# A change to a kernel

A Trainium2 kernel in raw Bass. Each change is traced through the code before it is run; then its result is given, and at the end why.

## The inputs

The reference program's inputs, by name, type and shape:

~~~text
x: float32 [2, 512, 128]
cond_1024: float32 [2, 128]
L0_cond_wi: float32 [128, 128]
L0_cond_ni: float32 [128]
L0_cond_wf: float32 [128, 128]
L0_cond_nf: float32 [128]
L0_cond_wg: float32 [128, 128]
L0_cond_ng: float32 [128]
L0_cond_wo: float32 [128, 128]
L0_cond_no_: float32 [128]
L0_cond_gn: float32 [128]
L0_cond_wm1: float32 [1024, 128]
L0_cond_nm1: float32 [128]
L0_cond_wm2: float32 [128, 512]
L0_cond_nm2: float32 [512]
L0_cond_wa0: float32 [128, 128]
L0_cond_na0: float32 [128]
L0_cond_wa1: float32 [1152, 128]
L0_cond_na1: float32 [128]
L0_cond_wa2: float32 [128, 576]
L0_cond_na2: float32 [576]
L0_cond_wa3: float32 [768, 128]
L0_cond_ba3: float32 [768]
L0_cond_na3: float32 [128]
L0_cond_wr: float32 [768]
L0_cond_wa4: float32 [768, 768]
L0_cond_ba4: float32 [768]
L0_cond_na4: float32 [768]
L1_cond_Wqkv: float32 [128, 384]
L1_cond_Wproj: float32 [128, 128]
L1_cond_bproj: float32 [128]
L1_cond_W1: float32 [128, 512]
L1_cond_b1: float32 [512]
L1_cond_W2: float32 [512, 128]
L1_cond_b2: float32 [128]
L1_cond_g1: float32 [128]
L1_cond_be1: float32 [128]
L1_cond_g2: float32 [128]
L1_cond_be2: float32 [128]
L1_cond_Wada: float32 [128, 768]
L1_cond_bada: float32 [768]
~~~

## The kernel

This version passes the check below. Parts that the changes do not touch are left out, as marked.

~~~python
from contextlib import ExitStack
import numpy as np
import concourse.bass as bass
import concourse.mybir as mybir
FP32 = mybir.dt.float32
BF16 = mybir.dt.bfloat16
ALU = mybir.AluOpType
ACT = mybir.ActivationFunctionType
AX = mybir.AxisListType
P = 128
B = 2
L = 512
D = 128
# ... lines 14 to 16 left out
MLP = 4 * D
# ... lines 18 to 32 left out
MW, MW_N = _spans(("wi", D), ("wf", D), ("wg", D), ("wo", D), ("wm1", 2 * MLP), ("wm2", MLP))
LW, LW_N = _spans(("Wada", OUT6), ("Wqkv", 3 * D), ("Wproj", D), ("W1", MLP), ("W2", MLP), ("Wqk0", 2 * D))
CR, CR_N = _spans(("c", D), ("na0", D), ("na1", D), ("na2", ADAC * P), ("na3", D), ("sel", 2 * P))
BR, BR_N = _spans(("ni", D), ("nf", D), ("ng", D), ("gn", D), ("no", D), ("nm1", D), ("nm2", MLP),
                  ("ba4", OUT6), ("bproj", D), ("b2", D))
# ... lines 38 to 44 left out
WCOUNT = {"wa0": D * D, "wa1": 2 * ADA * D, "wa2": D * ADA, "wa3": OUT6 * D, "wi": D * D, "wf": D * D,
          "wg": D * D, "wo": D * D, "wm1": 2 * MLP * D, "wm2": D * MLP, "wa4": OUT6 * OUT6}
# ... lines 47 to 86 left out
SEMAPHORES = [
    "atT_pe", "atT_ready", "at_pe", "attn_ready", "biased", "c_gate", "c_mean", "c_sq", "c_sum", "c_mx", "c_mxb", "s3_pe", "c_mm", "c_q", "c_root", "c_row",
    "c_scale", "c_ssq", "c_tr", "c_xq", "consts_set", "dve_seq", "fT_pe", "fT_ready", "g_ready",
    "gate_pe", "gated", "gelu_ready", "h_ready", "half_ready", "hrow_pe", "inv_ready", "ld_bcast", "ld_col",
    "ld_const", "ld_l1", "ld_masks", "s3_diag", "ld_mainw", "ld_rows", "ld_x", "ln_bias", "ln_root", "xhat_mid", "ln_var", "low_ready", "m_dq", "m_mean", "m_mm",
    "m_q", "m_q_act", "m_root", "m_ssq", "m_tr", "m_xq", "main_magic", "main_ready", "main_rounded", "masks_ready",
    "minv_ready", "mod_copied", "mod_pe", "mod_ready", "mx_ready", "niT_pe", "ni_ready", "nm_copied", "nm_hi", "nm_left", "nm_mid", "nm_ready", "o_ready",
    "p_ready", "par_ready", "part0", "part1", "part2", "pr_pe", "prod_ready", "pv_pe", "pv_ready", "qk_pe",
# ... lines 95 to 99 left out
def build(nc, x, cond_w, wa4, cond_rows, main_w, l1_w, bcast_rows, cols, rows1, consts, out):
    with ExitStack() as ctx:
        def allocator(stack):
            return lambda name, shape, dt=FP32: stack.enter_context(nc.sbuf_tensor(name, shape, dt))
        ps = ctx.enter_context(nc.psum_tensor("ps", [P, 8 * 512], FP32))
        def bank(i, n=1):
            return ps[:, i * 512:(i + n) * 512]
# ... lines 107 to 112 left out
        lw = sb("lw", [P, LW_N])
# ... lines 114 to 126 left out
        wproj_g = sb("wproj_g", [P, B, D])
        bproj_g = sb("bproj_g", [P, B, D])
        w2_g = sb("w2_g", [P, B, MLP])
        b2_g = sb("b2_g", [P, B, D])
# ... lines 131 to 161 left out
        gates = mt("gates", [P, 2, B, D])
# ... lines 163 to 193 left out
        sg = [[lt(f"sg{b}{i}", [P, MLP]) for i in range(2)] for b in range(B)]
        prod = [[lt(f"prod{b}{i}", [P, MLP]) for i in range(2)] for b in range(B)]
        uh = [lt(f"uh{b}", [P, NT, MLP]) for b in range(B)]
        xh = [lt(f"xh{b}", [P, MLP // P, L], BF16) for b in range(B)]
# ... lines 198 to 205 left out
        S = {n: ctx.enter_context(nc.semaphore(n)) for n in SEMAPHORES}
# ... lines 207 to 210 left out
        ident = k_f[:, slice(*KC["ident"])]
        ident_b = k_b[:, slice(*KC["ident"])]
        def k_of(name, rows):
            return k_b[rows, slice(*KC[name])]
        def half_rows(j, n=ROWS):
            first = j // 2 * ROWS
            return slice(first, first + n)
        def slot_head(g, j):
            return g * 2 + j % 2
        def tok(t, n=D):
            return slice(t * n, (t + 1) * n)
        def tiles(b):
            return slice(b * NT, (b + 1) * NT)
        def over_tiles(v):
            return v.unsqueeze(1).to_broadcast([P, NT, v.shape[-1]])
        def brow_of(name):
            return brow[:, slice(*BR[name])]
# ... lines 228 to 245 left out
        def over_chunks(v):
            return v.unsqueeze(1).to_broadcast([P, OC, B])
        def ccol_of(name):
            return ccol[:, slice(*CC[name])]
# ... lines 250 to 262 left out
        def _(sp):
            sp.dma_start(crow[:, :], cond_rows).then_inc(S["ld_rows"], 16)
            for i, name in enumerate(("wa0", "wa1", "wa2", "wa3")):
                sp.dma_start(cw[:, slice(*CW[name])], cond_w[:, slice(*CW[name])]).then_inc(ld_cw[i], 16)
# ... lines 267 to 274 left out
                             wa4[:, half * i * OUT6:half * (i + 1) * OUT6].rearrange("p (c n) -> p c n", n=OUT6)
                             ).then_inc(ld_w4[i], 16)
            sp.dma_start(mw[:, :], main_w).then_inc(S["ld_mainw"], 16)
            sp.dma_start(brow[:, :], bcast_rows.to_broadcast([P, BR_N])).then_inc(S["ld_bcast"], 16)
            sp.dma_start(row1[:, :], rows1).then_inc(S["ld_l1"], 16)
            sp.dma_start(lw[:, :], l1_w).then_inc(S["ld_l1"], 16)
            z = KC["kone"][1]
            sp.dma_start(k_f[:, z:], consts[:, z:]).then_inc(S["ld_masks"], 16)
            sp.wait_ge(S["stack_init"], B)
            stack_parts(sp, 0, 0)
            for n in range(B * NG):
                b, g = divmod(n, NG)
                sp.wait_ge(S["nm_copied"], n + 1)
                for half in range(2):
                    sp.dma_start(QS[b][half * ROWS + SROWS:half * ROWS + XROWS, 2 * g:2 * g + 2, :],
                                 nmT[n % 2][half * 3 * HG // 2:(half + 1) * 3 * HG // 2, :]
                                 ).then_inc(nm_stacked[n % 2], 16)
                if n < 2:
                    stack_parts(sp, 1, 0, ((0,), (1, 2))[n])
            for b in range(B):
                sp.wait_ge(S["y_ready"], b + 1)
                sp.dma_start(out[:, b * NT * D:(b + 1) * NT * D].rearrange("p (t d) -> p t d", d=D),
                             xs[:, tiles(b), :]).then_inc(S["stored"], 16)
            sp.wait_ge(S["stored"], 16 * B)
        @block.gpsimd
        def _(pool):
            nc.gpsimd.memset(ones[:, :], 1.0).then_inc(S["consts_set"], 1)
            nc.gpsimd.memset(mhalf[:, :], -0.5).then_inc(S["consts_set"], 1)
            nc.gpsimd.memset(cu[:, :], 0.0).then_inc(S["consts_set"], 1)
            for b in range(B):
                nc.gpsimd.memset(KS[b][:, :, :].bitcast(FP32), BF16_ONES).then_inc(S["stack_init"], 1)
            pool.wait_ge(S["consts_set"], 3)
            def root(r, v):
                return nc.gpsimd.tensor_tensor(r, v, mhalf[0:v.shape[0], 0:v.shape[-1]], ALU.pow)
            def low(dst, src, name):
                c = WCOL[name]
                nc.gpsimd.tensor_scalar(dst, src, whalf[:, 1, c:c + 1], None, ALU.is_lt).then_inc(S["low_ready"], 1)
            def c_root(n, k):
                pool.wait_ge(S["c_mean"], n + 1)
                root(cs_of(k, 2), cs_of(k, 1)).then_inc(S["c_root"], 1)
            c_root(0, 0)
            c_root(1, 1)
            pool.wait_ge(S["half_ready"], 3)
            pool.wait_ge(S["wa1_ready"], 1)
            a, z = CW["wa3"]
            low(cwq[:, a:z], cw[:, a:z], "wa3")
            c_root(2, 2)
            c_root(3, 3)
            for b, (mean, r) in enumerate(((M_RMS, R_RMS), (M_NA, R_NA))):
                pool.wait_ge(S["c_mean"], 4 + b + 1)
                root(colv_of(r), colv_of(mean)).then_inc(S["c_root"], 1)
                pool.wait_ge(S["ln_var"], b + 1)
                root(rstd[:, tiles(b)], veps[:, tiles(b)]).then_inc(S["ln_root"], 1)
            for stage in range(3):
# ... lines 329 to 349 stand in the diff
            for stage in range(3, 5):
                if stage == 3:
                    pool.wait_ge(S["mx_ready"], B + 1)
                    nc.gpsimd.tensor_tensor(u3[0][:, 0, :, :], mx[0][:, :, :], over_tiles(brow_of("nm1")), ALU.mult
                                            ).then_inc(S["ug_ready"], 1)
                if stage == 4:
                    for t in range(NT):
                        for b in range(B if t < NT - 1 else 1):
                            pool.wait_ge(S["prod_ready"], B * t + b + 1)
                            nc.gpsimd.tensor_tensor(uh[b][:, t, :], prod[b][t % 2][:, :], brow_of("nm2"), ALU.mult
                                                    ).then_inc(S["uh_raw"], 1)
# ... lines 361 to 366 stand in the diff
            pool.wait_ge(S["x2_ready"], B)
            pool.wait_ge(S["ln_root"], 3 * B)
            for b in range(B):
                nc.gpsimd.memset(V1[b][:, :, :, HD:HD + 1], 1.0).then_inc(S["v_ones"], 1)
                pool.wait_ge(S["stack_init"], B)
                stack_parts(pool, b, 1)
            pool.wait_ge(S["gated"], 4 * B)
            pool.wait_ge(S["xhat_ready"], B)
            for b in range(B):
                nc.gpsimd.tensor_tensor(xs[:, tiles(b), :], xs[:, tiles(b), :], over_tiles(bproj_g[:, b, :]), ALU.add
                                        ).then_inc(S["biased"], 1)
            def split_maxima(n):
                nm = negmax[n % 2][:, :, :].rearrange("p t (a h) -> p t a h", a=2)
                left = nmrest[:, :, :].rearrange("p t (a h) -> p t a h", a=2)
                pt = nmpart[n % 2]
                pool.wait_ge(S["s_used"], len(S_ITEMS) * (n + 1))
                nc.gpsimd.tensor_copy(pt[:, :, :, 0, :], nm).then_inc(S["nm_hi"], 1)
                pool.wait_ge(S["nm_hi"], n + 1)
                nc.gpsimd.tensor_tensor(left, nm, pt[:, :, :, 0, :], ALU.subtract).then_inc(S["nm_left"], 1)
                pool.wait_ge(S["nm_left"], n + 1)
                nc.gpsimd.tensor_copy(pt[:, :, :, 1, :], left).then_inc(S["nm_mid"], 1)
                pool.wait_ge(S["nm_mid"], n + 1)
                nc.gpsimd.tensor_tensor(pt[:, :, :, 2, :], left, pt[:, :, :, 1, :], ALU.subtract
                                        ).then_inc(S["nm_ready"], 1)
            for n in range(N_GROUPS):
                split_maxima(n)
            for b in range(B):
                pool.wait_ge(S["ln_var"], 3 * B + b + 1)
                root(rstd[:, tiles(b)], veps[:, tiles(b)]).then_inc(S["ln_root"], 1)
                pool.wait_ge(S["xhat_ready"], B + b + 1)
                nc.gpsimd.tensor_tensor(xs[:, tiles(b), :], xs[:, tiles(b), :], over_tiles(b2_g[:, b, :]), ALU.add
                                        ).then_inc(S["biased"], 1)
        @block.scalar
        def _(act):
            def magnitudes(src, name, c=0):
                nc.scalar.activation(junk[:, 0:src.shape[-1]], src, ACT.Abs,
                                     accum_out=wsum[:, WCOL[name] + c:WCOL[name] + c + 1]
                                     ).then_inc(S["wsum_ready"], 1)
            def load_table(fn, i):
                nc.scalar.activation(unused[:, i:i + 1], ones[:, 0:1], fn)
            act.wait_ge(S["consts_set"], 3)
            act.wait_ge(S["ld_rows"], 16)
            nc.scalar.activation(cy[:, 0:D], crow_of("c"), ACT.Silu).then_inc(S["silu_c"], 1)
            act.wait_ge(S["ld_col"], 16)
            nc.scalar.activation(scT[:, :], ccol[:, slice(*CC["cT"])], ACT.Silu).then_inc(S["silu_c"], 1)
            act.wait_ge(S["silu_c"], 1)
            nc.scalar.activation(junk[0:B, 0:D], cy[:, 0:D], ACT.Square, accum_out=cs_of(0, 0)).then_inc(S["c_ssq"], 1)
            for i, name in enumerate(("wa0", "wa1", "wa2", "wa3")):
                act.wait_ge(ld_cw[i], 16)
                act.wait_ge(S["c_ssq"], 1)
                if i:
                    act.wait_ge(S["wsum_ready"], i)
                magnitudes(cw[:, slice(*CW[name])], name)
            act.wait_ge(S["c_row"], 1)
# ... lines 421 to 425 left out
            wa1 = slice(*CW["wa1"])
            nc.scalar.activation(cw[:, wa1], cw[:, wa1], ACT.Copy, bias=MAGIC, scale=winv[:, 1:2]
                                 ).then_inc(S["wa1_magic"], 1)
            act.wait_ge(S["wa1_magic"], 1)
            nc.scalar.activation(cwq[:, wa1], cw[:, wa1], ACT.Copy, bias=-MAGIC).then_inc(S["wa1_rounded"], 1)
            act.wait_ge(S["wa2_inv"], 1)
            wa2 = slice(*CW["wa2"])
            nc.scalar.activation(cw[:, wa2], cw[:, wa2], ACT.Copy, bias=MAGIC, scale=winv[:, 2:3]
                                 ).then_inc(S["wa2_magic"], 1)
            act.wait_ge(S["wa2_magic"], 1)
            nc.scalar.activation(cwq[:, wa2], cw[:, wa2], ACT.Copy, bias=-MAGIC).then_inc(S["wa2_rounded"], 1)
# ... lines 437 to 460 left out
            for i, name in enumerate(MAIN[:4]):
                act.wait_ge(S["wsum_ready"], 10 + i)
                magnitudes(mw[:, slice(*MW[name])], name)
            def round4(c):
                nc.scalar.activation(w4[:, c, :], w4[:, c, :], ACT.Copy, bias=MAGIC, scale=winv[:, 10:11]
                                     ).then_inc(S["w4_magic"], 1)
                act.wait_ge(S["w4_magic"], c + 1)
                nc.scalar.activation(w4q[:, c, :], w4[:, c, :], ACT.Copy, bias=-MAGIC).then_inc(S["w4_rounded"], 1)
# ... lines 469 to 471 left out
            def centre(b, n, done):
                act.wait_ge(S["ln_bias"], n)
                for t in range(b * NT, b * NT + NT):
                    ins = nc.scalar.activation(xhat[:, t, :], xs[:, t, :], ACT.Identity, bias=nbias[:, t:t + 1],
                                               scale=rstd[:, t:t + 1])
                ins.then_inc(done, 1)
            def scale_main(first, end):
                for i in range(first, end):
                    a, z = MW[MAIN[i]]
                    c = WCOL[MAIN[i]]
                    act.wait_ge(S["inv_ready"], 2 if i < 4 else 3)
                    nc.scalar.activation(mw[:, a:z], mw[:, a:z], ACT.Copy, bias=MAGIC, scale=winv[:, c:c + 1]
                                         ).then_inc(S["main_magic"], 1)
            def round_main(first, end):
                for i in range(first, end):
                    a, z = MW[MAIN[i]]
                    act.wait_ge(S["main_magic"], i + 1)
                    nc.scalar.activation(mwq[:, a:z], mw[:, a:z], ACT.Copy, bias=-MAGIC).then_inc(S["main_rounded"], 1)
            ssqs = [0]
            def squares(src, b, stage, width=D, ts=range(NT)):
                ring = 4 if width == D else 2
                for t in ts:
                    old = ssqs[0] - (ring - 1 if width == D or ssqs[0] > 4 * B * NT else 0)
                    if old > 0:
                        act.wait_ge(S["m_ssq"], old)
                    at = ssqs[0] % ring * width
                    nc.scalar.activation(junk[:, at:at + width], src(t), ACT.Square,
                                         accum_out=ssq[b][:, stage, t:t + 1]).then_inc(S["m_ssq"], 1)
                    ssqs[0] += 1
            def to_columns(dst, src, n):
                act.wait_ge(S["m_tr"], n + 1)
                nc.scalar.activation(dst, src, ACT.Copy, bias=-MAGIC).then_inc(S["m_xq"], 1)
            def normed_squares(b):
                act.wait_ge(S["mx_ready"], b + 1)
                squares(lambda t: mx[b][:, t, :], b, 0)
            centre(0, 1, S["xhat_first"])
            scale_main(0, 4)
            round_main(0, 4)
            act.wait_ge(S["wsum_ready"], 14)
            normed_squares(0)
            centre(1, 2, S["xhat_first"])
            def gate(b, j):
                act.wait_ge(S["m_mm"], 3 * b + j + 1)
                act.wait_ge(S["m_dq"], b + 1)
                for t in range(NT):
                    ins = nc.scalar.activation(fg[b][:, j, t, :], bank(4 * b + (3, 0, 1)[j])[:, tok(t)], ACT.Sigmoid,
                                               scale=dq[b][:, j, t:t + 1])
                ins.then_inc(S["sig_ready"], 1)
            load_table(ACT.Sigmoid, 0)
            for b in range(B):
                act.wait_ge(S["minv_ready"], b + 1)
                for t in range(NT):
                    nc.scalar.activation(u3[b][:, 2, t, :], u3[b][:, 2, t, :], ACT.Copy, bias=MAGIC,
                                         scale=minv[b][:, 2, t:t + 1]).then_inc(S["m_q_act"], 1)
                for j in range(3):
                    to_columns(xq3[b][:, j, :], bank(4 * b + j), 3 * b + j)
                if b == 0:
                    normed_squares(1)
                gate(b, 1)
                gate(b, 0)
# ... lines 532 to 540 stand in the diff
            act.wait_ge(S["hrow_pe"], 1)
            squares(lambda t: bank(0)[:, tok(t)], 0, 1)
            act.wait_ge(S["masks_ready"], 1)
            act.wait_ge(S["picks_init"], 1)
            for i, parts in enumerate((Q_PART, K_PART)):
                for p in range(3):
                    slots = [s for s, q in enumerate(parts) if q == p]
                    step = slots[1] - slots[0] if len(slots) > 1 else 1
                    for half in range(2):
                        dst = picks[:, i, p, :, half * ROWS:(half + 1) * ROWS].rearrange("c h (s d) -> c h s d", d=HD)
                        src = ident_b[:, half * ROWS:half * ROWS + HP * HD].rearrange("c (d h) -> c h d", h=HP)
                        nc.scalar.activation(dst[:, :, slots[0]:slots[-1] + 1:step, :],
                                             src.unsqueeze(2).to_broadcast([P, HP, len(slots), HD]), ACT.Copy
                                             ).then_inc(S["picks_ready"], 1)
            act.wait_ge(S["m_ssq"], 3 * NT)
            for i in range(4, 6):
                act.wait_ge(S["wsum_ready"], 10 + i)
                magnitudes(mw[:, slice(*MW[MAIN[i]])], MAIN[i])
            act.wait_ge(S["wsum_ready"], 16)
            act.wait_ge(S["hrow_pe"], 2)
            squares(lambda t: bank(4)[:, tok(t)], 1, 1)
            act.wait_ge(S["o_ready"], 1)
            squares(lambda t: orow[0][:, t, :], 0, 2)
            scale_main(4, 6)
            act.wait_ge(S["o_ready"], 2)
            squares(lambda t: orow[1][:, t, :], 1, 2)
            def quantise(b, stage, dst):
                act.wait_ge(S["minv_ready"], B * (stage - 1) + b + 1)
                for t in range(NT // 2, NT):
                    nc.scalar.activation(dst[:, t, :], dst[:, t, :], ACT.Copy, bias=MAGIC,
                                         scale=minv[b][:, 0, t:t + 1]
                                         ).then_inc(S["uh_ready_act" if stage == 4 else "m_q_act"], 1)
            for b in range(B):
                quantise(b, 2, u3[b][:, 0, :, :])
# ... lines 575 to 582 stand in the diff
            def silu_gate(b, t):
                act.wait_ge(S["wm1_pe"], B * t + b + 1)
                act.wait_ge(S["m_dq"], B * 2 + b + 1)
                if t >= 2:
                    act.wait_ge(S["prod_ready"], B * (t - 2) + b + 1)
                nc.scalar.activation(sg[b][t % 2][:, :], bank(4 * b + 2 * (t % 2)), ACT.Silu,
                                     scale=dq[b][:, 0, t:t + 1]).then_inc(S["sg_ready"], 1)
            quantise(0, 3, u3[0][:, 0, :, :])
            to_columns(xq3[0][:, 1, :], bank(3), 8)
            quantise(1, 3, u3[1][:, 0, :, :])
            silu_gate(0, 0)
            to_columns(xq3[1][:, 1, :], bank(7), 9)
            silu_gate(1, 0)
            for t in range(1, NT + 1):
                for b in range(B):
                    if t < NT:
                        silu_gate(b, t)
                    if t >= 1:
                        act.wait_ge(S["prod_ready"], B * (t - 1) + b + 1)
                        squares(lambda t: prod[b][t % 2][:, :], b, 4, MLP, [t - 1])
            for b in range(B):
                quantise(b, 4, uh[b][:, :, :])
            for b in range(B):
                act.wait_ge(S["uhT_pe"], b + 1)
                for c in range(MLP // P // 2):
                    nc.scalar.activation(xh[b][:, c, :], bank(4 * b + c), ACT.Copy, bias=-MAGIC
                                         ).then_inc(S["xh_ready"], 1)
            def modulate_columns(b, i):
                act.wait_ge(S["xhatT_pe"], B * i + b + 1)
                src = bank((1, XHAT_BANKS[b])[i])
                nc.scalar.activation(xmT[b][:, :], src, ACT.Identity, bias=scol[:, i, b:b + 1],
                                     scale=gcol[:, i, b:b + 1]).then_inc(S["xmT_ready"], 1)
            def columns_of_attention(b):
                act.wait_ge(S["atT_pe"], b + 1)
                nc.scalar.activation(xmT[b][:, :], bank(ATT_BANKS[b]), ACT.Copy).then_inc(S["atT_ready"], 1)
            act.wait_ge(S["mod_ready"], 2)
            modulate_columns(0, 0)
            act.wait_ge(S["x2_ready"], B)
            act.wait_ge(S["stack_init"], B)
            def picked(g, low, i, n, bk):
                act.wait_ge(S["picked_pe"], n)
                if i == 0:
                    ins = nc.scalar.activation(QS[0][:, slot_head(g, low), :], bank(bk), ACT.Copy)
                else:
                    ins = nc.scalar.activation(KS[0][:, slot_head(g, low), :], bank(bk), ACT.Identity,
                                               bias=k_f[:, KC["kone"][0]:KC["kone"][1]])
                ins.then_inc(S["picked_act"], 1)
            def picked_second(v):
                low, i = divmod(v, 2)
                picked(1, low, i, 4 + v + 1, PICK_BANKS[v % 2])
            for b in range(B):
                for i in range(2):
                    act.wait_ge(S["qk_pe"], 2 * b + i + 1)
                    nc.scalar.activation(part[b][i][0][:, :], bank(2 + i), ACT.Copy,
                                         scale=QK_SCALE[i]).then_inc(S["part0"], 1)
                if b == 0:
                    centre(1, 2 * B + 1, S["xhat_ready"])
                if b == 1:
                    picked_second(0)
                for i in range(2):
                    act.wait_ge(S["rest_ready"], 2 * b + i + 1)
                    nc.scalar.activation(part[b][i][1][:, :], rest[b][i][:, :], ACT.Copy).then_inc(S["part1"], 1)
# ... lines 645 to 652 left out
                nc.scalar.activation(V1[b][:, :, :, 0:HD].rearrange("p t h d -> p (t h) d"),
                                     bank(0).rearrange("p (n d) -> p n d", d=HD), ACT.Copy
# ... lines 655 to 662 left out
            def copy_values(n):
# ... lines 664 to 666 left out
                nc.scalar.activation(pvs[n % 2][:, :], bank(PV_BANKS[n]), ACT.Copy).then_inc(S["pv_ready"], 1)
            def copy_maxima(n):
# ... lines 669 to 672 left out
                nc.scalar.activation(nmT[n % 2][:, :], bank(S_BANKS[k % 3])[0:3 * HG, 0:L // 2].bitcast(BF16), ACT.Copy
# ... lines 674 to 693 left out
            def gelu(b, cs=range(MLP // P)):
# ... lines 695 to 705 left out
        def _(dve):
# ... lines 707 to 717 left out
            def means(first, n, total, i):
                cols = slice(first, first + n)
# ... lines 720 to 730 left out
            def main_means(first, n, total, bk):
                cols = slice(first, first + n)
# ... lines 733 to 820 left out
            ternary(weights("wa0"), cw[:, slice(*CW["wa0"])], "wa0")
# ... lines 822 to 853 left out
            high(weights("wa3"), cw[:, slice(*CW["wa3"])], "wa3", 1)
# ... lines 855 to 891 left out
            then(V.tensor_tensor(gc[:, :, :], gc[:, :, :], ccol_of("wr").unsqueeze(2).to_broadcast([P, OC, B]), ALU.mult))
            V.tensor_tensor(sqc[:, 1, :, :], gc[:, :, :], gc[:, :, :], ALU.mult).then_inc(S["c_sq"], 1)
            then(V.tensor_tensor(uc[:, :, :], gc[:, :, :], ccol_of("na4").unsqueeze(2).to_broadcast([P, OC, B]), ALU.mult))
# ... lines 895 to 919 left out
            def parameters(b, i):
                cols = slice((0, 512)[i], (512, OUT6)[i])
                dve.wait_ge(S["c_mm"], 5 + 2 * b + i)
                then(V.scalar_tensor_tensor(par[:, b, cols], bank(PARAM_BANKS[b][i])[:, 0:cols.stop - cols.start], dq4[:, b:b + 1],
                                            brow_of("ba4")[:, cols], ALU.mult, ALU.add))
            def modulate(b, i):
                then(V.scalar_tensor_tensor(mx[b][:, :, :], par_of(b, i + 1), 1.0, xhat[:, tiles(b), :],
                                            ALU.add, ALU.mult))
                V.tensor_tensor(mx[b][:, :, :], mx[b][:, :, :], par_of(b, i), ALU.add).then_inc(S["mx_ready"], 1)
            def m_mean(b, stage, width=D, eps=1e-8):
                dve.wait_ge(S["m_ssq"], (B * stage + b + 1) * NT if width == D else B * NT * (stage + 1) - (B - 1 - b))
                V.tensor_scalar(vms[b][:, stage, :], ssq[b][:, stage, :], 1.0 / width, eps, ALU.mult, ALU.add
                                ).then_inc(S["m_mean"], 1)
            def m_steps(b, stage):
                n = 3 if stage == 0 else 1
                dve.wait_ge(S["m_root"], B * stage + b + 1)
                then(V.scalar_tensor_tensor(guard[b][:, :], vms[b][:, stage, :], CLIP / 127, rms[b][:, stage, :],
                                            ALU.mult, ALU.mult))
                then(V.scalar_tensor_tensor(stepq[b][:, 0:n, :], amax[b][:, 0:n, :], 1.0 / 127,
                                            guard[b][:, :].unsqueeze(1).to_broadcast([P, n, NT]),
                                            ALU.mult, ALU.max))
                ins = V.reciprocal(minv[b][:, 0:n, :], stepq[b][:, 0:n, :])
                n = B * (0, 0, 1, 2, 3)[stage] + b + 1
                ins.then_inc(S["minv_ready"], 1)
                dve.wait_ge(S["minv_ready"], n)
            def m_scales(b, stage, names):
                for j, name in enumerate(names):
                    ins = V.scalar_tensor_tensor(dq[b][:, j, :], stepq[b][:, j, :], mean_of(name), rms[b][:, stage, :],
# ... lines 948 to 950 left out
            def m_quantise(b, j, ts=range(NT)):
# ... lines 952 to 954 left out
                ins.then_inc(S["m_q"], 1)
            def main_clip(first, end):
                cols = slice(MW[MAIN[first]][0], MW[MAIN[end - 1]][1])
                dve.wait_ge(S["main_rounded"], end)
                V.tensor_scalar(mwq[:, cols], mwq[:, cols], -1.0, 1.0, ALU.max, ALU.min).then_inc(S["main_ready"], 1)
            for b in range(B):
# ... lines 961 to 965 left out
                dve.wait_ge(S["mx_ready"], b + 1)
                then(V.tensor_tensor(u3[b][:, :, :, :], mx[b][:, :, :].unsqueeze(1).to_broadcast([P, 3, NT, D]),
                                     brow[:, 0:3 * D].rearrange("p (j d) -> p j d", d=D).unsqueeze(2)
                                     .to_broadcast([P, 3, NT, D]), ALU.mult))
# ... lines 970 to 989 left out
            def output_gate(b):
                dve.wait_ge(S["sig_ready"], 3 * b + 3)
                silu(b, 2)
                V.tensor_tensor(fg[b][:, 2, :, :], fg[b][:, 2, :, :], over_tiles(brow_of("gn")), ALU.mult
# ... lines 994 to 999 left out
            def output_rows(b):
# ... lines 1001 to 1007 left out
                then(V.tensor_tensor(u3[b][:, 0, :, :], orow[b][:, :, :], over_tiles(brow_of("no")), ALU.mult))
# ... lines 1009 to 1032 left out
            def layer_columns():
                dve.wait_ge(S["mod_copied"], 1)
                then(V.tensor_tensor(modc[:, :, :], modraw[:, :].rearrange("p (i b) -> p i b", b=B),
                                     ccol[:, slice(*CC["bada"])].unsqueeze(2).to_broadcast([P, 4, B]), ALU.add))
# ... lines 1037 to 1064 left out
            for b in range(B):
                dve.wait_ge(S["xhat_mid"], b + 1)
# ... lines 1067 to 1071 left out
            dve.wait_ge(S["mx_ready"], 2 * B)
            then(V.tensor_tensor(u3[1][:, 0, :, :], mx[1][:, :, :], over_tiles(brow_of("nm1")), ALU.mult))
# ... lines 1074 to 1086 left out
            for t in range(NT):
                for b in range(B):
                    if t < NT:
# ... lines 1090 to 1094 left out
                        V.scalar_tensor_tensor(prod[b][t % 2][:, :], bank(4 * b + 2 * (t % 2) + 1),
                                               dq[b][:, 0, t:t + 1], sg[b][t % 2][:, :], ALU.mult, ALU.mult
                                               ).then_inc(S["prod_ready"], 1)
# ... lines 1098 to 1100 left out
            dve.wait_ge(S["prod_ready"], B * NT)
            then(V.tensor_tensor(uh[1][:, NT - 1, :], prod[1][(NT - 1) % 2][:, :], brow_of("nm2"), ALU.mult))
            gated_maximum(1, NT - 1)
            m_mean(0, 4, MLP)
            m_mean(1, 4, MLP)
# ... lines 1106 to 1114 left out
            def gated_copies(b):
                dve.wait_ge(S["uhT_pe"], b + 1)
                for c in range(MLP // P // 2, MLP // P):
# ... lines 1118 to 1156 left out
            def divide(n):
# ... lines 1158 to 1161 left out
                V.tensor_tensor(attn[b][:, :, g * HG * HD:(g + 1) * HG * HD].rearrange("p t (h d) -> p t h d", d=HD),
                                src[:, :, 0:HD].rearrange("p (t h) d -> p t h d", h=HG),
                                rden[n % 2][:, :, :].rearrange("p (t h) d -> p t h d", h=HG)
                                .to_broadcast([P, NT, HG, HD]), ALU.mult).then_inc(S["attn_ready"], 1)
# ... lines 1166 to 1198 left out
        def _(pe):
# ... lines 1200 to 1246 left out
                         sqc[:, i, :, :].rearrange("p c b -> p (c b)"), start=True, stop=True).then_inc(S["c_sum"], 1)
            column_sum(0)
            column_sum(1)
            pe.wait_ge(S["c_mx"], 1)
            for b in range(B):
                ins = T.matmul(bank(5)[:, tok(b)], colv[:, MX_P, b:b + 1].to_broadcast([P, P]),
                               ident, start=True, stop=True)
            ins.then_inc(S["c_mxb"], 1)
            pe.wait_ge(S["c_xq"], 5)
            def parameter_product(b, a):
                z = min(a + 512, OUT6)
                for c in range(OC):
                    pe.wait_ge(S["w4_ready"], c + 1)
                    ins = T.matmul(bank(PARAM_BANKS[b][a // 512])[:, 0:z - a], cxq[:, c, b:b + 1].to_broadcast([P, P]),
                                   w4q[:, c, a:z], start=(c == 0), stop=(c == OC - 1))
                ins.then_inc(S["c_mm"], 1)
            for b in range(B):
                parameter_product(b, 0)
                parameter_product(b, 512)
            def layer_shifts():
                pe.wait_ge(S["ld_l1"], 32)
                pe.wait_ge(S["silu_c"], 2)
                a = LW["Wada"][0]
                for i, j in enumerate((0, 1, 3, 4)):
                    ins = T.matmul(bank(4)[:, 16 + B * i:16 + B * (i + 1)], lw[:, a + j * D:a + (j + 1) * D], scT[:, :],
                                   start=True, stop=True)
                ins.then_inc(S["mod_pe"], 1)
            def layer_gates():
                a = LW["Wada"][0]
                g0 = R1["bgate"][0]
                pe.wait_ge(S["inv_ready"], 2)
                for i, j in enumerate((2, 5)):
                    for b in range(B):
                        dst = bank(7)[:, (2 * i + b) * D:(2 * i + b + 1) * D]
                        T.matmul(dst, scT[:, b:b + 1].to_broadcast([P, P]), lw[:, a + j * D:a + (j + 1) * D],
                                 start=True, stop=False)
                        ins = T.matmul(dst, ones[0:1, :], row1[:, g0 + i * D:g0 + (i + 1) * D], start=False, stop=True)
                ins.then_inc(S["gate_pe"], 1)
            def to_columns(dst, src, done):
                for t in range(NT):
                    ins = T.transpose(dst[:, tok(t)], src(t), ident)
                ins.then_inc(done, 1)
            def rows_product(b, dst, j, name, done):
                for t in range(NT):
                    ins = T.matmul(dst[:, tok(t)], xq3[b][:, j, tok(t)], weights(name), start=True, stop=True)
                ins.then_inc(done, 1)
            def idle_products(n, bk):
                for _ in range(n):
                    T.matmul(bank(bk).rearrange("p (r n) -> p r n", n=P), ident_b,
                             ident_b.unsqueeze(1).to_broadcast([P, NT, P]), start=True, stop=True)
            pe.wait_ge(S["masks_ready"], 1)
            def input_columns(b):
                pe.wait_ge(S["ni_ready"], b + 1)
                to_columns(bank(4 * b + 3), lambda t: orow[b][:, t, :], S["niT_pe"])
# ... lines 1301 to 1310 stand in the diff
                    else:
                        pe.wait_ge(S["m_q_act"], NT * (b + 1))
                    to_columns(bank(4 * b + j), lambda t: u3[b][:, j, t, :], S["m_tr"])
                pe.wait_ge(S["main_ready"], 1)
                if b:
                    input_columns(0)
                for j, name in enumerate(("wi", "wf", "wg")):
                    pe.wait_ge(S["m_xq"], 3 * b + j + 1)
# ... lines 1319 to 1331 stand in the diff
            pe.wait_ge(S["fT_ready"], 1)
            totals(8, 2, 16, 2)
            idle_products(8, 1)
            pe.wait_ge(S["o_ready"], 2)
            idle_products(8, 1)
            def output_columns(b):
                pe.wait_ge(S["m_q"], 4 + b + 1)
                pe.wait_ge(S["m_q_act"], B * NT + NT // 2 * (b + 1))
                to_columns(bank(4 * b + 1), lambda t: u3[b][:, 0, t, :], S["m_tr"])
            def output_product(b):
# ... lines 1342 to 1351 stand in the diff
            idle_products(8, 1)
            pe.wait_ge(S["mx_ready"], B + 1)
            idle_products(10, 1)
            pe.wait_ge(S["mx_ready"], B + 2)
            idle_products(12, 1)
            def gated_input(b):
                pe.wait_ge(S["m_q"], 6 + b + 1)
                pe.wait_ge(S["m_q_act"], B * NT + NT // 2 * (B + b + 1))
                to_columns(bank(4 * b + 3), lambda t: u3[b][:, 0, t, :], S["m_tr"])
# ... lines 1361 to 1366 stand in the diff
                    if t >= 2:
                        pe.wait_ge(S["prod_ready"], B * (t - 2) + b + 1)
                    for j in range(2):
                        ins = T.matmul(bank(4 * b + 2 * (t % 2) + j), xq3[b][:, 1, tok(t)],
                                       weights("wm1")[:, j * MLP:(j + 1) * MLP], start=True, stop=True)
                    ins.then_inc(S["wm1_pe"], 1)
            def gated_columns(b, ts):
                half = NT // 2
                for t in ts:
                    if t < half:
                        pe.wait_ge(S["uh_ready"], half * b + t + 1)
                    else:
                        pe.wait_ge(S["uh_ready_act"], half * b + t - half + 1)
                    for c in range(MLP // P):
                        ins = T.transpose(bank(4 * b + c)[:, tok(t)], uh[b][:, t, tok(c)], ident)
                if ts[-1] == NT - 1:
                    ins.then_inc(S["uhT_pe"], 1)
            def second_product(b):
                pe.wait_ge(S["xh_ready"], 2 * (b + 1))
                pe.wait_ge(S["xh_ready_dve"], 2 * (b + 1))
                for t in range(NT):
                    for c in range(MLP // P):
# ... lines 1389 to 1398 stand in the diff
            gated_columns(1, [2, 3])
            idle_products(11, 1)
            second_product(1)
            def pick(g, low, i, p, bk):
                pe.wait_ge((S["part0"], S["part1"], S["part2"])[p], i + 1)
                return T.matmul(bank(bk), picks[:, i, p, slot_head(g, low), :], part[0][i][p][:, :],
                                start=(p == 0), stop=(p == 2))
            def project_rows(b):
                pe.wait_ge(S["xmT_ready"], b + 1)
                a = LW[("Wqk0", "Wqkv")[b]][0]
                for i in range(2):
                    if b:
                        pe.wait_ge(S["rest_ready"], i + 1)
                    T.matmul(bank(2 + i), lw[:, a + i * D:a + (i + 1) * D], xmT[b][:, :],
                             start=True, stop=True).then_inc(S["qk_pe"], 1)
                a = LW["Wqkv"][0]
                if b:
                    pe.wait_ge(S["v_ready"], 1)
                for t in range(NT):
                    ins = T.matmul(bank(0)[:, tok(t)], xmT[b][:, tok(t)], lw[:, a + 2 * D:a + 3 * D],
                                   start=True, stop=True)
                ins.then_inc(S["v_pe"], 1)
            pe.wait_ge(S["xhat_ready"], 1)
            to_columns(bank(1), lambda t: xhat[:, t, :], S["xhatT_pe"])
            project_rows(0)
            pe.wait_ge(S["picks_ready"], 12)
            pe.wait_ge(S["masks_ready"], 2)
            pe.wait_ge(S["x2_ready"], B)
            for p in range(2):
                for low in range(2):
                    for i in range(2):
                        pick(0, low, i, p, 4 + 2 * low + i)
            pe.wait_ge(S["xhat_ready"], 2)
            to_columns(bank(1), lambda t: xhat[:, NT + t, :], S["xhatT_pe"])
            for low in range(2):
                for i in range(2):
                    pick(0, low, i, 2, 4 + 2 * low + i).then_inc(S["picked_pe"], 1)
            project_rows(1)
            def bank_free(k):
                if k >= 3 and USES[k - 3][1] == "maxima":
                    pe.wait_ge(S["nm_copied"], USES[k - 3][0] + 1)
                elif k >= 3:
                    pe.wait_ge(S["s_used"], SCORES[k - 3])
            def score_item(n, i):
                b, g = divmod(n, NG)
                k = NUMBER[n, i]
                qt, h0, nh = S_ITEMS[i]
                w = (qt + 1) * P
                bank_free(k)
                if i == 0 and n < PICKED:
                    pe.wait_ge(S["picked_act"], (2, 6)[n])
                    pe.wait_ge(S["picked_dve"], 2)
                elif i == 0:
                    pe.wait_ge(q_stacked[b], 32 * len(Q_PART))
# ... lines 1453 to 1519 left out
            def projection(b):
                pe.wait_ge(S["gated"], 4 * B)
                pe.wait_ge(S["atT_ready"], b + 1)
                for t in range(NT):
                    ins = T.matmul(bank(PROJ_BANKS[b])[:, tok(t)], xmT[b][:, tok(t)], wproj_g[:, b, :],
# ... lines 1525 to 1529 left out
            def up(b, cs):
                pe.wait_ge(S["xmT_ready"], B + b + 1)
                a = LW["W1"][0]
                for c in cs:
                    T.matmul(bank(W1_BANKS[b][c]), lw[:, a + c * P:a + (c + 1) * P], xmT[b][:, :],
                             start=True, stop=True).then_inc(S["w1_pe"], 1)
            def down(b, t, c, dst):
                pe.wait_ge(S["gelu_ready"], 4 * b + c + 1)
                return T.matmul(dst, hid[b][:, c * L + t * P:c * L + (t + 1) * P], w2_g[:, b, c * D:(c + 1) * D],
                                start=(c == 0), stop=(c == MLP // P - 1))
# ... lines 1540 to 1592 left out
            for t in range(NT):
                for c in range(MLP // P):
# ... lines 1595 to 1599 left out
            for c in range(MLP // P):
# ... lines 1601 to 1662 left out
~~~

## The check

Each version is built for the chip and then run in the instruction-level simulator with its race detector on. The run must end, and the outputs must be finite and agree with the reference within bounds. A version can fail by a data race, a semaphore race, a deadlock, NaN or inf, wrong values, a read of memory that it has not written, or a refusal by the build. The simulator fills memory that was never written with NaN and refuses most reads of bytes that still belong to an earlier tile. The race detector takes semaphore waits and drains, with what follows from them, as order. Queue order serves between TensorE's matmuls and transposes, except in the row-tile case below; on another engine it does not order a compute instruction's write after an earlier compute instruction's read, whatever the distance. It also counts as data races, when nothing orders them, two engines on one PSUM bank and 32-partition quadrant, reads included; two matmuls from different row tiles of one tiling mode into one bank and quadrant; and two Pool instructions in which different Q7 cores both read or both write the same 16 partitions, the cores being counted from each operand's start partition. A wait on an engine's compute instruction covers its earlier compute instructions. Most reads of SBUF or PSUM bytes last written under another tensor's name are refused, padding included.

## Change 1, to the kernel above

~~~diff
--- before.py
+++ after.py
@@ -329,21 +329,6 @@
                 for b in range(B):
                     pool.wait_ge(S["m_mean"], B * stage + b + 1)
                     root(rms[b][:, stage, :], vms[b][:, stage, :]).then_inc(S["m_root"], 1)
-                if stage == 0:
-                    pool.wait_ge(S["mod_copied"], 2)
-                    pool.wait_ge(S["m_q"], 4)
-                    for b in range(B):
-                        ga, gm = gates[:, 0, b, :], gates[:, 1, b, :]
-                        nc.gpsimd.tensor_tensor(wproj_g[:, b, :], lw[:, slice(*LW["Wproj"])], ga, ALU.mult
-                                                ).then_inc(S["gated"], 1)
-                        nc.gpsimd.tensor_tensor(bproj_g[:, b, :], brow_of("bproj"), ga, ALU.mult
-                                                ).then_inc(S["gated"], 1)
-                        nc.gpsimd.tensor_tensor(w2_g[:, b, :].rearrange("p (c n) -> p c n", n=D),
-                                                lw[:, slice(*LW["W2"])].rearrange("p (c n) -> p c n", n=D),
-                                                gm.unsqueeze(1).to_broadcast([P, MLP // P, D]), ALU.mult
-                                                ).then_inc(S["gated"], 1)
-                        nc.gpsimd.tensor_tensor(b2_g[:, b, :], brow_of("b2"), gm, ALU.mult
-                                                ).then_inc(S["gated"], 1)
             for b in range(B):
                 pool.wait_ge(S["ln_var"], B + b + 1)
                 root(rstd[:, tiles(b)], veps[:, tiles(b)]).then_inc(S["ln_root"], 1)
@@ -361,6 +346,20 @@
                 for b in range(B):
                     pool.wait_ge(S["m_mean"], B * stage + b + 1)
                     root(rms[b][:, stage, :], vms[b][:, stage, :]).then_inc(S["m_root"], 1)
+            pool.wait_ge(S["mod_copied"], 2)
+            pool.wait_ge(S["m_q"], 4)
+            for b in range(B):
+                ga, gm = gates[:, 0, b, :], gates[:, 1, b, :]
+                nc.gpsimd.tensor_tensor(wproj_g[:, b, :], lw[:, slice(*LW["Wproj"])], ga, ALU.mult
+                                        ).then_inc(S["gated"], 1)
+                nc.gpsimd.tensor_tensor(bproj_g[:, b, :], brow_of("bproj"), ga, ALU.mult
+                                        ).then_inc(S["gated"], 1)
+                nc.gpsimd.tensor_tensor(w2_g[:, b, :].rearrange("p (c n) -> p c n", n=D),
+                                        lw[:, slice(*LW["W2"])].rearrange("p (c n) -> p c n", n=D),
+                                        gm.unsqueeze(1).to_broadcast([P, MLP // P, D]), ALU.mult
+                                        ).then_inc(S["gated"], 1)
+                nc.gpsimd.tensor_tensor(b2_g[:, b, :], brow_of("b2"), gm, ALU.mult
+                                        ).then_inc(S["gated"], 1)
             for b in range(B):
                 pool.wait_ge(S["ln_var"], 2 * B + b + 1)
                 root(rstd[:, tiles(b)], veps[:, tiles(b)]).then_inc(S["ln_root"], 1)
@@ -532,9 +531,6 @@
                 if b == 0:
                     act.wait_ge(S["mod_pe"], 1)
                     nc.scalar.activation(modraw[:, :], bank(4)[:, 16:16 + 4 * B], ACT.Copy).then_inc(S["mod_copied"], 1)
-                    act.wait_ge(S["gate_pe"], 1)
-                    nc.scalar.activation(gates[:, :, :, :].rearrange("p i b d -> p (i b d)"), bank(7), ACT.Copy
-                                         ).then_inc(S["mod_copied"], 1)
                 gate(b, 2)
                 act.wait_ge(S["fT_pe"], b + 1)
                 nc.scalar.activation(fT[b][:, :], bank(4 * b + 2), ACT.Copy).then_inc(S["fT_ready"], 1)
@@ -575,8 +571,11 @@
                 to_columns(xq3[b][:, 0, :], bank(4 * b + 1), 6 + b)
             round_main(4, 6)
             load_table(ACT.Silu, 1)
-            for b in range(B):
-                centre(b, B + b + 1, S["xhat_mid"])
+            centre(0, B + 1, S["xhat_mid"])
+            act.wait_ge(S["gate_pe"], 1)
+            nc.scalar.activation(gates[:, :, :, :].rearrange("p i b d -> p (i b d)"), bank(7), ACT.Copy
+                                 ).then_inc(S["mod_copied"], 1)
+            centre(1, B + 2, S["xhat_mid"])
             for b in range(B):
                 act.wait_ge(S["mx_ready"], B + b + 1)
                 squares(lambda t: mx[b][:, t, :], b, 3)
@@ -1301,10 +1300,10 @@
             def scanned_rows(b):
                 pe.wait_ge(S["h_ready"], b + 1)
                 to_columns(bank(4 * b), lambda t: hT[b][:, tok(t)], S["hrow_pe"])
-            idle_products(11, 2)
+            idle_products(19, 2)
             for b in range(B):
                 if b:
-                    pe.wait_ge(S["mod_copied"], 2)
+                    pe.wait_ge(S["mod_copied"], 1)
                 for j in range(3):
                     if j < 2:
                         pe.wait_ge(S["m_q"], 2 * b + j + 1)
@@ -1319,13 +1318,14 @@
                     rows_product(b, bank(4 * b + (3, 0, 1)[j]), j, name, S["m_mm"])
                 if b == 0:
                     layer_shifts()
-                    layer_gates()
+                    pe.wait_ge(S["mx_ready"], 2)
+                    idle_products(10, 5)
                 pe.wait_ge(S["sig_ready"], 3 * b + 1)
                 to_columns(bank(4 * b + 2), lambda t: fg[b][:, 1, t, :], S["fT_pe"])
                 if b == 0:
-                    pe.wait_ge(S["mx_ready"], 2)
-                    idle_products(8, 5)
+                    idle_products(9, 5)
             scanned_rows(0)
+            idle_products(8, 4)
             input_columns(1)
             idle_products(8, 4)
             scanned_rows(1)
@@ -1342,10 +1342,12 @@
                 pe.wait_ge(S["m_xq"], 6 + b + 1)
                 rows_product(b, bank(4 * b + 2), 0, "wo", S["m_mm"])
             output_columns(0)
+            idle_products(3, 0)
             output_product(0)
             output_columns(1)
+            idle_products(3, 0)
             output_product(1)
-            idle_products(9, 1)
+            layer_gates()
             pe.wait_ge(S["ln_var"], B + 1)
             idle_products(10, 1)
             pe.wait_ge(S["ln_var"], B + 2)
@@ -1361,6 +1363,8 @@
             for t in range(NT):
                 for b in range(B):
                     if t == 0:
+                        if b:
+                            pe.wait_ge(S["mod_copied"], 2)
                         gated_input(b)
                         pe.wait_ge(S["m_xq"], 8 + b + 1)
                         pe.wait_ge(S["main_ready"], 2)
@@ -1389,10 +1393,12 @@
                         ins = T.matmul(bank(4 * b)[:, tok(t)], xh[b][:, c, tok(t)], weights("wm2", c),
                                        start=(c == 0), stop=(c == MLP // P - 1))
                 ins.then_inc(S["wm2_pe"], 1)
+            pe.wait_ge(S["prod_ready"], B * 2 + 1)
+            idle_products(16, 0)
             pe.wait_ge(S["prod_ready"], B * NT)
-            idle_products(10, 0)
+            idle_products(8, 0)
             pe.wait_ge(S["uh_raw"], B * NT - 1)
-            idle_products(6, 0)
+            idle_products(9, 0)
             gated_columns(0, [0, 1, 2, 3])
             gated_columns(1, [0, 1])
             second_product(0)
~~~

### Trace

1. The hunks, in order.
 - Pool: the block writing `wproj_g`, `bproj_g`, `w2_g`, `b2_g` leaves stage 0 and lands after stages 3 and 4. Its waits `mod_copied` 2 and `m_q` 4 go with it.
 - ACT: the bank 7 copy into `gates` (`gate_pe` 1, second `mod_copied`) moves between `centre(0, B + 1, ...)` and `centre(1, B + 2, ...)`.
 - PE head: 19 idle products on bank 2; `mod_copied` goes from 2 to 1 before b=1.
 - PE: `layer_gates()` moves after `output_product(1)`; `mx_ready` 2 is waited earlier; idles are added on banks 5 and 4, and on bank 0 between output steps.
 - PE: `mod_copied` 2 is waited before `gated_input(1)`.
 - PE: 16 idles on bank 0 after `prod_ready` 5; two later counts change.

2. Does ACT's new `gate_pe` wait close a cycle? `layer_gates` increments after `output_product(1)`, which needs `m_xq` 6+1+1 = 8. ACT supplies that in `to_columns(..., 6 + b)`, before `centre(0, B + 1)`. The functions's inputs were waited in `layer_shifts`: `ld_l1` 32 and `silu_c` 2. Its `inv_ready` 2 is already needed by `scale_main(0, 4)`. ACT first waits `ln_bias` 3, which follows `ln_var` 3 and Pool's root. Pool reaches that root without the gated block in front. PE waits for nothing from the new ACT copy before `layer_gates()`. No cycle appears.

3. Who holds bank 7 around its new write? For b=1, `rows_product` writes wi into bank 4+3 = 7. `gate(1, 0)` reads it, and `input_columns(1)` waits `ni_ready` 2 before rewriting it. The transposed input feeds the scan. `scanned_rows(1)` waits `h_ready` 2 and later PE waits `o_ready` 2, both before `layer_gates`. The scan's DVE lines are left out, but `h_ready` 2 is its result. Each of the four 128-column groups is `start=True` then `start=False`, finished before the next group starts. The Trainium skill's PSUM page says a start clears bits and not data, so the finished columns survive.

4. The next bank 7 write is `gated_input(1)`, transposing into 4+3 = 7. At t=0, b=1 it now follows `pe.wait_ge(S["mod_copied"], 2)`. At t=0, b=0 the writes go to banks 3, 0 and 1; b=1 products at t=0 use 4 and 5. The first wm1 product in bank 7 is at t=1, b=1, later in the queue. The ACT copy is ordered before all of it.

5. Does `mod_copied` 1 suffice before the b=1 front loop? Increment 1 is the `modraw` read of bank 4, increment 2 the `gates` read of bank 7. The loop writes banks 4, 5, 6 and then 7, while `gates` data is not in bank 7 yet. Bank 4 is the only one of the two pending. Both increments come from ACT in the same order as before, so `layer_columns`, waiting 1, still means `modraw`.

6. Can the earlier `mx_ready` 2 wait hang? ACT runs `normed_squares(1)`, waiting `mx_ready` 2, ahead of `gate(0, 1)`. Thus `sig_ready` 1, which PE already required before the fT transposes, implied `mx_ready` 2. The moved wait asks nothing newer. The idle writes of bank 5 now precede `sig_ready` 1. Could a DVE parameter or mean read of bank 5 still be running? `main_ready` 1 lies behind the first main inverses, and `mx_ready` 2 behind the modulation of b=1. PARAM_BANKS and the calls are left out. The same guard preceded the old bank 5 idles, but `sig_ready` 1 also covered DVE through `m_dq` 1, so this retains a little doubt.

7. The new `idle_products(8, 4)` sits before `input_columns(1)`. Bank 4 for b=1 holds wf, since `(3, 0, 1)[1]` is 0. `gate(1, 1)` is its reader and gives `sig_ready` 3+1 = 4, waited before the b=1 fT transposes. The earlier bank 4 read by `to_columns` is `m_xq` 4, waited before that product. fT transposes `fg[b][:, 1]` straight from the sigmoid, so no DVE multiply of bank 4 is needed. That closes on `pe.wait_ge(S["sig_ready"], 3 * b + 1)`.

8. The three idles on bank 0 after `output_columns(0)`: the last contents are the scanned rows of b=0. ACT's squares of bank 0 are counts 9 to 12 of `m_ssq`. Quantising for `m_q` 5 descends from the stage 2 mean, which waits `m_ssq` (4+1)*4 = 20. DVE's output rows precede `o_ready`, and PE waited `o_ready` 2. Both readers are finished; the second triple adds no reader.

9. The 16 late idles on bank 0: the last wm1 product there is t=2, b=0. ACT reads bank 0 into `sg`, DVE multiplies with it and gives `prod_ready` 2*2+0+1 = 5. The new wait is `B * 2 + 1` = 5. Products at t=3, b=0 use banks 2 and 3. The idle data is later overwritten by `gated_columns(0, ...)`. This is ordered exactly, without one count to spare.

10. Removing Pool's early waits: did they protect the `rstd` rewrite after `ln_var` 3? `mod_copied` 2 used to put ACT's first `centre` reads before it. Now Pool has passed stage 0, `m_mean` 2, which DVE gives after `m_ssq` 8. ACT's eighth square follows `centre(1, 2, S["xhat_first"])`, and a wait covers the engine's earlier instructions. The WAR is closed. The moved block keeps both of its own waits.

11. `gated` 8 is waited for by Pool itself and `projection`; `down` reads `w2_g` later in PE's queue. `gates` is read-only on Pool and all operands are SBUF, legal there; the bank 7 read stays on ACT. But does the later `gates` read outlive its bytes? `gates` comes from `mt`, while `sg`, `prod`, `uh`, `xh` come from `lt`. If `lt` reuses `mt` space, ACT's `sg` writes would strike `gates` before Pool reads. The stack lines are left out, so no overlap is shown. Attention tensors written after `xhat_ready` follow `ln_root` 5, an instruction Pool now issues after the block, so that wait covers the reads.

12. Waiting counts: `gated` still reaches 8, `mod_copied` 2, `gate_pe` 1. Pool's delayed block needs `mod_copied` 2, given well before stage 3 squares, so the later root of `rstd` is reached.

13. No printed line yields a certain fault. The riskiest shown access is the bank 7 rewrite in `gated_input(1)`, closed by `pe.wait_ge(S["mod_copied"], 2)`. What remains is the unseen placement of `gates` against the `lt` tensors and the bank 5 parameter reads; either would give a race or a refused read. The forecast is a pass.

Verdict before the run: it passes the check (chance of passing: 70 in 100).

### Result

The version passed the check. It also gave the right result on a Trainium2 chip.

## Why change 1 passed

A near version failed with a data race:

~~~text
PsumBankConflict: PSUM bank conflict (core 0): PE WRITE(ps) and the earlier Activation READ(ps) both use PSUM bank 4, partitions 0-31, and nothing orders them: the earlier instruction is Activation instruction #78 and engine PE is only synchronized with Activation instructions through #73.
Prior Instruction I-479 : ACT Activation wait:S[mod_pe]>=1 out=[dt.float32@modraw_set:[[8, 128], [1, 8]]] in=[dt.float32@ps_set+2064:[[4096, 128], [1, 8]], 0, 1, 0] func=ActivationFunctionType.Copy  update:S[mod_copied]++1
[cut]
~~~

From that version to this one:

~~~diff
--- before.py
+++ after.py
@@ -1303,4 +1303,6 @@
             idle_products(19, 2)
             for b in range(B):
+                if b:
+                    pe.wait_ge(S["mod_copied"], 1)
                 for j in range(3):
                     if j < 2:
~~~

A place shown to break easily is PSUM bank 4. `layer_shifts()` writes columns 16 to 23 there and ACT copies them to `modraw`. In the b=1 trip, PE's first `to_columns(bank(4 * b + j), ...)` then writes bank 4. The kept line is `pe.wait_ge(S["mod_copied"], 1)`. Its first increment is the `modraw` copy, while the second, as before, is the `gates` copy of bank 7, which now comes much later.

The near version differs only by lacking that wait, and its message names the PE write and the ACT read of bank 4. The read offset 2064 is 4 * 512 + 16. ACT issues `gate(0, 1)`, `gate(0, 0)`, then the copy, and PE's b=0 wait `sig_ready` 1 reaches only the first gate. With four instructions per gate, this fits #73 against #78: four lie between. The old count of 2 protected the same read and also the `gates` read of bank 7.

The rule comes from the check and the message: two engines on one bank and quadrant need an order. The PSUM page agrees that such overlap is a hardware error. Bank 7's copy is guarded later by `pe.wait_ge(S["mod_copied"], 2)` before `gated_input(1)`; removing that wait was not run. This version gave the right result on the chip.

The trace in hindsight. Step 5 decided it: increment 1 of `mod_copied` is the bank 4 read, increment 2 the bank 7 read, and b=1 reuses bank 4 first. It did not add that `sig_ready` 1 stops short of the `modraw` copy; the near message supplies this. Step 13 ranks bank 7 as riskiest, while the near run shows that bank 4 depends on its wait. Recounts hold: `m_xq` 8, `m_ssq` 8 and 20, `prod_ready` 5, `gated` 8. Steps 3, 6 and 11 rested partly on left-out lines: the scan, the bank 5 readers and the `mt`/`lt` placement. The pass leaves no race reported at any of these under the check.

To carry over. When one of two reads counted by a semaphore moves later and a wait is lowered, match each count to its PSUM bank. Then check that the lowered wait still precedes the first rewrite of the bank whose read stayed, and that the moved read has its own wait before its bank is rewritten.
